# A change to a kernel

A Trainium2 kernel in Tile for eight cores. Each change is traced through the code before it is run; then its result is given, and at the end why.

## The inputs

The reference program's inputs, by name, type and shape, before any split over the cores:

~~~text
L0_attn_x: bfloat16 [8, 512, 128]
L0_ffn_gate_weight: bfloat16 [64, 128]
L0_ffn_e_bias: bfloat16 [64]
L0_ffn_w1: bfloat16 [64, 64, 128]
L0_ffn_w2: bfloat16 [64, 128, 64]
L0_ffn_w3: bfloat16 [64, 64, 128]
L0_ffn_shared_gate: bfloat16 [128, 128]
L0_ffn_shared_up: bfloat16 [128, 128]
L0_ffn_shared_down: bfloat16 [128, 128]
~~~

## The kernel

This version passes the check below.

~~~python
import ml_dtypes
import numpy as np
import concourse.bass as bass
from concourse import mybir
BF = mybir.dt.bfloat16
FP16 = mybir.dt.float16
F32 = mybir.dt.float32
ACT = mybir.ActivationFunctionType
ALU = mybir.AluOpType
AX = mybir.AxisListType
GROUPS = [list(range(8))]
def input_shard_spec():
    a = ("core_a", "core_b", "hbm")
    return {
        "L0_attn_x": (a, None, None),
        "L0_ffn_w1": (a, None, None),
        "L0_ffn_w2": (a, None, None),
        "L0_ffn_w3": (a, None, None),
    }
def kernel(tc, ins, outs):
    nc = tc.nc
    x, gate, ebias = ins["L0_attn_x"], ins["L0_ffn_gate_weight"], ins["L0_ffn_e_bias"]
    w1, w2, w3 = ins["L0_ffn_w1"], ins["L0_ffn_w2"], ins["L0_ffn_w3"]
    sg, su, sd = ins["L0_ffn_shared_gate"], ins["L0_ffn_shared_up"], ins["L0_ffn_shared_down"]
    out = outs[0]
    bf = ml_dtypes.bfloat16
    ident = np.eye(128, dtype=np.float32)
    c = np.arange(896)[None, :]
    ustep = (c - 384 >= np.arange(128)[:, None]).astype(np.float32)
    cb_np = np.concatenate([ustep, np.repeat(np.eye(128)[:, :64], 64, axis=1)], axis=1).astype(bf)
    p = np.arange(128)
    tiny = np.broadcast_to(-(np.arange(64) + 1) * 1e-20, (128, 64)).astype(np.float32)
    hmask = (p[:, None] // 8 == np.arange(16)[None, :]).astype(np.float32)
    ca_np = np.concatenate([ident.astype(bf), hmask.view(bf)], axis=1)
    cf_np = np.concatenate([tiny, ident], axis=1).astype(np.float32)
    lt_np = (np.arange(8)[None, :] < np.arange(8)[:, None]).astype(np.float32)
    ca_d = nc.inline_tensor(ca_np, name="ca_tab")
    cb_d = nc.inline_tensor(cb_np, name="cb_tab")
    cf_d = nc.inline_tensor(cf_np, name="cf_tab")
    lt_d = nc.inline_tensor(lt_np, name="lt_tab")
    wk_d = nc.dram_tensor("wk_dram", [64, 512], BF)
    from contextlib import ExitStack
    BANK = 2048
    NPE = 0
    with ExitStack() as es:
        cp = es.enter_context(tc.sbuf_pool(name="const", bufs=1))
        wp = es.enter_context(tc.sbuf_pool(name="work", bufs=2))
        pp = es.enter_context(tc.psum_pool(name="pp", bufs=1))
        def ptile(shape, dt, tag, bank, bufs=1):
            return pp.tile(shape, dt, name=tag, tag=tag, offset=bank * BANK, bufs=bufs)
        def rt(shape, dt=F32):
            return ptile(shape, dt, "rt", 7)
        nmh = cp.tile([128, 1], F32, name="nmh")
        nc.gpsimd.memset(nmh[:], -0.5)
        zero = cp.tile([128, 512], BF, name="zero")
        nc.vector.memset(zero[:], 0.0)
        def warm(n, width=512):
            pz = ptile([128, 512], F32, "po", 6)
            for _ in range(n):
                nc.tensor.matmul(pz[:, 0:width], zero[:, 0:128], zero[:, 0:width], start=True, stop=True)
        mean_w = cp.tile([128, 1], BF, name="mean_w")
        nc.gpsimd.memset(mean_w[:], 1.0 / 512)
        warm(5)
        ca = cp.tile([128, 160], BF, name="ca")
        nc.scalar.dma_start(out=ca[:], in_=ca_d[:, :])
        x_sb = cp.tile([128, 4, 128], BF, name="x_sb")
        nc.sync.dma_start(out=x_sb[:], in_=x[0].rearrange("(k p) d -> p k d", p=128))
        cf = cp.tile([128, 192], F32, name="cf")
        nc.sync.dma_start(out=cf[:], in_=cf_d[:, :])
        idb = ca[:, 0:128]
        hm = ca[:, 128:160].bitcast(F32)
        tiny_t, idf = cf[:, 0:64], cf[:, 64:192]
        graw = cp.tile([64, 128], BF, name="graw")
        nc.sync.dma_start(out=graw[:], in_=gate[:, :])
        w13raw = cp.tile([128, 2, 4, 128], BF, name="w13raw")
        w2raw = cp.tile([128, 8, 64], BF, name="w2raw")
        nc.sync.dma_start(out=w13raw[:, 0], in_=w1.rearrange("e f h -> (e f) h").rearrange("(q p) h -> p q h", p=128))
        nc.sync.dma_start(out=w13raw[:, 1], in_=w3.rearrange("e f h -> (e f) h").rearrange("(q p) h -> p q h", p=128))
        nc.sync.dma_start(out=w2raw[:], in_=w2.rearrange("e h f -> h e f"))
        eb_b = cp.tile([128, 64], BF, name="eb_b")
        nc.sync.dma_start(out=eb_b[:], in_=ebias[:].unsqueeze(0).broadcast_to([128, 64]))
        sraw = cp.tile([128, 3, 128], BF, name="sraw")
        nc.sync.dma_start(out=sraw[:, 0], in_=sg[:, :])
        nc.sync.dma_start(out=sraw[:, 1], in_=su[:, :])
        nc.sync.dma_start(out=sraw[:, 2], in_=sd[:, :])
        cb = cp.tile([128, 896], BF, name="cb")
        nc.sync.dma_start(out=cb[:], in_=cb_d[:, 0:896])
        ust = cb[:, 0:896]
        sel = cp.tile([64, 4096], BF, name="sel")
        nc.sync.dma_start(out=sel[:], in_=cb_d[0:64, 896:4992])
        pid = nc.sync.partition_id()
        lt = cp.tile([64, 8], F32, name="lt")
        nc.sync.dma_start(out=lt[:], in_=lt_d[bass.ds(pid, 1), :].broadcast_to([64, 8]))
        xT = cp.tile([128, 512], BF, name="xT")
        pts2 = [ptile([128, 256], BF, "tt", 4, 2) for _ in range(2)]
        for k in range(4):
            nc.tensor.transpose(pts2[k // 2][:, (k % 2) * 128 : (k % 2 + 1) * 128], x_sb[:, k], idb)
        pmu = rt([128, 1])
        for k in range(4):
            nc.tensor.matmul(pmu[:], x_sb[:, k], mean_w[:], start=(k == 0), stop=(k == 3))
        nc.vector.tensor_copy(xT[:, 0:256], pts2[0][:])
        nc.scalar.copy(xT[:, 256:512], pts2[1][:])
        xm = cp.tile([128, 4, 16, 128], BF, name="xm")
        def mask(eng, s, h):
            eng.tensor_scalar(xm[:, s, h], xT[:, s * 128 : (s + 1) * 128], hm[:, h : h + 1], None, ALU.mult)
        for h in range(2):
            mask(nc.vector, 0, h)
        warm(2)
        musum = cp.tile([128, 1], F32, name="musum")
        muf = cp.tile([128, 16], F32, name="muf")
        mub = cp.tile([128, 2, 16], BF, name="mub")
        nc.vector.tensor_copy(musum[:], pmu[:])
        nc.vector.tensor_scalar(muf[:], hm, musum[:], None, ALU.mult)
        nc.vector.tensor_copy(mub[:, 0], muf[:])
        nc.vector.tensor_tensor(mub[:, 1], muf[:], mub[:, 0], ALU.subtract)
        for h in range(2, 4):
            mask(nc.vector, 0, h)
        V = cp.tile([128, 64, 9], FP16, name="V")
        ck = cp.tile([128, 64], F32, name="ck")
        PE = {mybir.EngineType.PE}
        def prep_values():
            pkey = rt([128, 4, 16])
            for k in range(4):
                for c in range(2):
                    nc.tensor.matmul(pkey[:, k], xT[:, k * 128 : (k + 1) * 128], mub[:, c], start=(c == 0), stop=(c == 1))
            nc.scalar.activation(ck[:], pkey[:].rearrange("p k h -> p (k h)"), ACT.Exp, scale=-1.0)
            nc.vector.tensor_copy(V[:, :, 8], ck[:])
            nc.vector.tensor_tensor(
                V[:, :, 0:8],
                x_sb[:].rearrange("p k (h d) -> p (k h) d", d=8),
                ck[:].unsqueeze(2).broadcast_to([128, 64, 8]),
                ALU.mult,
            )
        wmine = cp.tile([128, 3, 512], BF, name="wmine")
        wall = cp.tile([128, 8, 3, 512], BF, name="wall")
        sT = cp.tile([128, 3, 128], BF, name="sT")
        gT = cp.tile([128, 64], F32, name="gT")
        ebp = cp.tile([128, 64], F32, name="ebp")
        def prep_weights():
            for m in range(3):
                ptw = rt([128, 512], BF)
                for q in range(4):
                    src = w13raw[:, m, q] if m < 2 else w2raw[:].rearrange("p e f -> p (e f)")[:, q * 128 : (q + 1) * 128]
                    nc.tensor.transpose(ptw[:, q * 128 : (q + 1) * 128], src, idb)
                    if q == 1:
                        yield
                nc.vector.tensor_copy(wmine[:, m], ptw[:])
                yield
            pts = rt([128, 512], BF)
            for m in range(3):
                nc.tensor.transpose(pts[:, m * 128 : (m + 1) * 128], sraw[:, m], idb)
            nc.tensor.transpose(pts[:, 384:448], graw[:], idb[0:64, 0:64])
            yield
            nc.vector.tensor_copy(sT[:], pts[:, 0:384].rearrange("p (a b) -> p a b", a=3))
            nc.vector.tensor_copy(gT[:], pts[:, 384:448])
            nc.vector.tensor_scalar(ebp[:], eb_b[:], 0.5, None, ALU.add)
            yield
            with tc.collective(replica_groups=GROUPS, shared_outs=[wall[:]], sems=1) as cc:
                (recv,) = cc.sems
                cc.remote_dma_broadcast_einops(
                    wall[:].rearrange("p r m f -> p r (m f)"),
                    wmine[:].rearrange("p m f -> p (m f)"),
                    remote_sem=recv,
                    repeat="R p f -> S p R f",
                )
                yield
                cc.wait_inc(recv, 16, acquire=[wall[:]])
            yield
        x1 = cp.tile([128, 4, 128], F32, name="x1")
        x1T = cp.tile([128, 512], BF, name="x1T")
        Msel = cp.tile([128, 4, 64], BF, name="Msel")
        wTs = cp.tile([64, 512], F32, name="wTs")
        estash = cp.tile([128, 6, 16, 128], BF, name="estash")
        stash_ix = {(1, 0): 0, (2, 0): 1, (3, 0): 2, (2, 1): 3, (3, 1): 4, (3, 2): 5}
        def ln_stats(src):
            st = wp.tile([128, 6], F32, name="st")
            nc.vector.bn_stats(st[:], src)
            mv = wp.tile([128, 2], F32, name="mv", bufs=3)
            nc.vector.bn_aggr(mv[:], st[:])
            ve = wp.tile([128, 1], F32, name="ve")
            rs = wp.tile([128, 1], F32, name="rs", bufs=3)
            nc.gpsimd.tensor_scalar(ve[:], mv[:, 1:2], 1.0, 1e-5, ALU.mult, ALU.add)
            nc.gpsimd.tensor_tensor(rs[:], ve[:], nmh[:], ALU.pow)
            return mv, rs
        def layernorm(dst, src):
            mv, rs = ln_stats(src)
            nc.vector.tensor_scalar(dst, src, mv[:, 0:1], rs[:], ALU.subtract, ALU.mult)
        units = [(s_, h0, nh) for s_, nh in ((0, 2), (1, 2), (2, 4), (3, 8)) for h0 in range(0, 16, nh)]
        def scores(s, h0, nh):
            nk = 4 - s
            w = nh * 128
            ps = ptile([128, 1024], F32, "S", 0, 2)
            for jj in range(nk):
                for c in range(0, w, 512):
                    c1 = min(w, c + 512)
                    nc.tensor.matmul(
                        ps[:, jj * w + c : jj * w + c1],
                        xT[:, (s + jj) * 128 : (s + jj + 1) * 128],
                        xm[:, s, h0 : h0 + nh].rearrange("p h t -> p (h t)")[:, c:c1],
                        start=True,
                        stop=True,
                    )
            es_t = wp.tile([128, 1024], BF, name="es_t", bufs=5)
            nc.scalar.activation(es_t[:, 0 : nk * w], ps[:, 0 : nk * w], ACT.Exp)
            return es_t
        def keep_transposed(s, h0, nh, es_t):
            nk = 4 - s
            if nk == 1:
                return
            ptt = ptile([128, nk - 1, nh, 128], BF, "tt", 4, 2)
            for jj in range(1, nk):
                for i in range(nh):
                    nc.tensor.transpose(ptt[:, jj - 1, i], es_t[:, (jj * nh + i) * 128 : (jj * nh + i + 1) * 128], idb)
            i0 = stash_ix[(s + 1, s)]
            nc.vector.tensor_copy(estash[:, i0 : i0 + nk - 1, h0 : h0 + nh], ptt[:])
        def pv(s, h0, nh, es_t, po):
            for i in range(nh):
                h = h0 + i
                for j in range(4):
                    lhs = (
                        es_t[:, ((j - s) * nh + i) * 128 : ((j - s) * nh + i + 1) * 128]
                        if j >= s
                        else estash[:, stash_ix[(s, j)], h]
                    )
                    nc.tensor.matmul(po[:, h], lhs, V[:, j * 16 + h], start=(j == 0), stop=(j == 3))
        def route(s, po):
            rc = wp.tile([128, 16], F32, name="rc")
            nc.vector.reciprocal(rc[:], po[:, :, 8])
            att = wp.tile([128, 128], F32, name="att")
            nc.vector.tensor_tensor(
                att[:].rearrange("p (h d) -> p h d", d=8),
                po[:, :, 0:8],
                rc[:].unsqueeze(2).broadcast_to([128, 16, 8]),
                ALU.mult,
            )
            yield 0
            ys = wp.tile([128, 128], F32, name="ys", bufs=3)
            nc.vector.tensor_tensor(ys[:], att[:], x_sb[:, s], ALU.add)
            mv, rs = ln_stats(ys[:])
            yield 1
            nc.vector.tensor_scalar(x1[:, s], ys[:], mv[:, 0:1], rs[:], ALU.subtract, ALU.mult)
            yield 2
            p1 = ptile([128, 128], F32, "po", 6) if s == 3 else rt([128, 128])
            nc.tensor.transpose(p1[:], x1[:, s], idf)
            yield 3
            x1Tf = wp.tile([128, 128], F32, name="x1Tf")
            if s >= 2:
                nc.scalar.copy(x1Tf[:], p1[:])
                nc.scalar.copy(x1T[:, s * 128 : (s + 1) * 128], p1[:])
            else:
                nc.vector.tensor_copy(x1Tf[:], p1[:])
                nc.gpsimd.tensor_copy(x1T[:, s * 128 : (s + 1) * 128], x1Tf[:])
            yield 4
            pl = rt([128, 64])
            nc.tensor.matmul(pl[:], x1Tf[:], gT[:], start=True, stop=True)
            th = wp.tile([128, 64], F32, name="th", bufs=3)
            nc.scalar.activation(th[:], pl[:], ACT.Tanh, scale=0.5)
            sc = wp.tile([128, 64], F32, name="sc", bufs=3)
            nc.gpsimd.tensor_scalar(sc[:], th[:], 0.5, 0.5, ALU.mult, ALU.add)
            yield 5
            sfc = wp.tile([128, 64], F32, name="sfc")
            nc.vector.scalar_tensor_tensor(sfc[:], th[:], 0.5, ebp[:], ALU.mult, ALU.add)
            m8 = wp.tile([128, 8, 8], F32, name="m8")
            for gidx in range(8):
                nc.vector.max(m8[:, gidx], sfc[:, gidx * 8 : (gidx + 1) * 8])
            gs = wp.tile([128, 8], F32, name="gs")
            nc.vector.tensor_tensor(gs[:], m8[:, :, 0], m8[:, :, 1], ALU.add)
            gm = wp.tile([128, 8], F32, name="gm")
            nc.vector.max(gm[:], gs[:])
            yield 6
            tmp = wp.tile([128, 64], F32, name="tmp", bufs=3)
            nc.vector.scalar_tensor_tensor(
                tmp[:].rearrange("p (a b) -> p a b", b=8),
                gs[:].unsqueeze(2).broadcast_to([128, 8, 8]),
                gm[:, 3:4],
                sfc[:].rearrange("p (a b) -> p a b", b=8),
                ALU.is_ge,
                ALU.mult,
            )
            nc.vector.tensor_tensor(tmp[:], tmp[:], tiny_t, ALU.add)
            t8 = wp.tile([128, 8], F32, name="t8", bufs=3)
            nc.vector.max(t8[:], tmp[:])
            nc.vector.tensor_scalar(Msel[:, s], tmp[:], t8[:, 7:8], None, ALU.is_ge)
            yield 7
            wu = wp.tile([128, 64], F32, name="wu", bufs=3)
            den = wp.tile([128, 1], F32, name="den")
            nc.vector.scalar_tensor_tensor(wu[:], tmp[:], t8[:, 7:8], sc[:], ALU.is_ge, ALU.mult, accum_out=den[:])
            nc.vector.tensor_scalar(den[:], den[:], 1e-20, 0.4, ALU.add, ALU.mult)
            nc.vector.reciprocal(den[:], den[:])
            (nc.gpsimd if s == 0 else nc.vector).tensor_scalar(wu[:], wu[:], den[:], None, ALU.mult)
            yield 8
            pw = rt([64, 128])
            nc.tensor.transpose(pw[:], wu[:], idf)
            yield 9
            nc.scalar.copy(wTs[:, s * 128 : (s + 1) * 128], pw[:])
            yield 10
        prs = cp.tile([128, 17, 2, 512], BF, name="prs")
        def wtile(j, m):
            return sT[:, m] if j == 32 else wall[:, j // 4, m, (j % 4) * 128 : (j % 4 + 1) * 128]
        def ffn_in(q, t, pool):
            n = (t * 16 + q) % 3
            pgu = ptile([128, 2, 2, 256], F32, "S", 0, 2) if n < 2 else ptile([128, 2, 2, 256], F32, "X", 4)
            tok = slice(256 * t, 256 * t + 256)
            k = 2 if q < 16 else 1
            for m in range(2):
                for i in range(k):
                    nc.tensor.matmul(pgu[:, m, i], wtile(2 * q + i, m), x1T[:, tok], start=True, stop=True)
            sl = wp.tile([128, 2, 256], BF, name="sl", bufs=4)
            nc.scalar.activation(sl[:, 0:k], pgu[:, 0, 0:k], ACT.Silu)
            if q < 16 and pool:
                ub = wp.tile([128, 2, 256], BF, name="ub", bufs=3)
                nc.scalar.copy(ub[:], pgu[:, 1])
                nc.gpsimd.tensor_tensor(prs[:, q, :, tok], ub[:], sl[:], ALU.mult)
            else:
                nc.vector.tensor_tensor(prs[:, q, 0:k, tok], pgu[:, 1, 0:k], sl[:, 0:k], ALU.mult)
        pws = prep_weights()
        R = {}
        plan = {8: [0], 10: [0], 11: [0], 12: [0], 13: [0], 14: [0], 15: [0], 16: [1], 17: [1, 0], 18: [1], 19: [1, 1], 20: [1, 2], 21: [1, 2]}
        mixed = {mybir.EngineType.PE, mybir.EngineType.Activation, mybir.EngineType.DVE, mybir.EngineType.Pool}
        with tc.manual_schedule(engines=mixed):
            ets = {0: scores(*units[0])}
            prep_values()
            ets[1] = scores(*units[1])
            warm(2)
            po = {}
            for n in range(len(units) + 1):
                if n < 6:
                    for h in range(2 * n + 4, 2 * n + 6):
                        mask(nc.vector, 0, h)
                if n < 12:
                    for h in range(4 * n, 4 * n + 4):
                        mask(nc.gpsimd, 1 + h // 16, h % 16)
                if n + 2 < len(units):
                    ets[n + 2] = scores(*units[n + 2])
                if n < 1:
                    warm(1)
                if n < len(units):
                    keep_transposed(*units[n], ets[n])
                if n > 0:
                    u = units[n - 1]
                    if u[1] == 0:
                        po[u[0]] = ptile([128, 16, 9], F32, "po", 6)
                    pv(*u, ets.pop(n - 1), po[u[0]])
                    if n == len(units) or units[n][0] != u[0]:
                        R[u[0]] = route(u[0], po[u[0]])
                        next(R[u[0]])
                for b in plan.get(n, []):
                    next(R[b])
                if 2 <= n < 11 or n == 21:
                    next(pws)
            nxt = iter([(q, t) for t in range(2) for q in range(17)])
            def ffn(k=1, pool=None):
                for _ in range(k):
                    ffn_in(*next(nxt), pool)
            next(R[2])
            next(R[3])
            next(R[2])
            next(R[2])
            ffn(1, True)
            next(R[2])
            next(R[3])
            next(R[3])
            ffn(1, True)
            next(R[2])
            next(R[3])
            next(R[3])
            ffn(2, True)
            next(R[3])
            next(R[3])
            ffn(1, True)
            pc = ptile([64, 512], F32, "pc", 6)
            for s in range(4):
                nc.tensor.matmul(pc[:], Msel[:, s], ust[:, 384 - 128 * s : 896 - 128 * s], start=(s == 0), stop=(s == 3))
            cmine = cp.tile([64, 1], F32, name="cmine")
            nc.vector.tensor_copy(cmine[:], pc[:, 511:512])
            call = cp.tile([64, 8, 1], F32, name="call")
            with tc.collective(replica_groups=GROUPS, shared_outs=[call[:]], sems=1) as cc:
                (recv,) = cc.sems
                cc.remote_dma_broadcast_einops(call[:], cmine[:], remote_sem=recv, repeat="R p f -> S p R f")
                next(R[1])
                next(R[2])
                next(R[3])
                ffn(1, False)
                for b in range(4):
                    next(R[b])
                    next(R[b])
                ffn(1, False)
                cc.wait_inc(recv, 16, acquire=[call[:]])
            ffn(1, False)
        cl = cp.tile([64, 8], F32, name="cl")
        nc.vector.tensor_tensor(cl[:], call[:].rearrange("p r f -> p (r f)"), lt[:], ALU.mult)
        thr = cp.tile([64, 1], F32, name="thr")
        nc.vector.reduce_sum(thr[:], cl[:], axis=AX.X)
        nc.vector.tensor_scalar(thr[:], thr[:], -1.0, 128.5, ALU.mult, ALU.add)
        wk = cp.tile([64, 512], BF, name="wk")
        nc.vector.scalar_tensor_tensor(wk[:], pc[:], thr[:], wTs[:], ALU.is_le, ALU.mult)
        nc.sync.dma_start(out=wk_d[:, :], in_=wk[:])
        wbc = cp.tile([128, 32, 512], BF, name="wbc")
        for t in range(2):
            for q in range(NPE // 2, 16, 5):
                q1 = min(16, q + 5)
                for h in range(2):
                    nc.sync.dma_start(
                        out=wbc[64 * h : 64 * h + 64, 2 * q : 2 * q1, 256 * t : 256 * t + 256],
                        in_=wk_d[4 * q : 4 * q1, 256 * t : 256 * t + 256]
                        .rearrange("(j e) t -> e j t", e=2)[h]
                        .unsqueeze(0)
                        .broadcast_to([64, 2 * (q1 - q), 256]),
                    )
        for q, t in nxt:
            ffn_in(q, t, q % 4 == 1)
        for q in range(NPE // 2):
            pb_ = ptile([128, 2, 512], F32, "S", 0, 2)
            for i in range(2):
                j = 2 * q + i
                nc.tensor.matmul(pb_[:, i], sel[:, j * 128 : (j + 1) * 128], wk[:], start=True, stop=True)
            nc.scalar.copy(wbc[:, 2 * q : 2 * q + 2], pb_[:])
        fin = cp.tile([128, 4, 128], BF, name="fin")
        every = cp.tile([128, 8, 2, 256], BF, name="every")
        for t in range(2):
            pacc = ptile([128, 2, 128], F32, "pacc", 6, 2)
            nc.tensor.matmul(pacc[:].rearrange("p a b -> p (a b)"), zero[:, 0:128], zero[:, 0:256], start=True, stop=False, skip_group_check=True)
            for q in [16] + list(range(16)):
                if q < 16:
                    pw_ = wp.tile([128, 2, 256], BF, name="pwt", bufs=4)
                    eng = nc.gpsimd if q % 4 == 3 else nc.vector
                    eng.tensor_tensor(
                        pw_[:], prs[:, q, :, 256 * t : 256 * t + 256], wbc[:, 2 * q : 2 * q + 2, 256 * t : 256 * t + 256], ALU.mult
                    )
                for i in range(2 if q < 16 else 1):
                    for s in range(2):
                        lhs = pw_[:, i, s * 128 : (s + 1) * 128] if q < 16 else prs[:, 16, 0, 256 * t + s * 128 : 256 * t + (s + 1) * 128]
                        nc.tensor.matmul(pacc[:, s], lhs, wtile(2 * q + i, 2), start=False, stop=(q == 15 and i == 1), skip_group_check=True)
            for s in range(2):
                y2 = wp.tile([128, 128], F32, name="y2")
                nc.vector.tensor_tensor(y2[:], pacc[:, s], x1[:, 2 * t + s], ALU.add)
                layernorm(fin[:, 2 * t + s], y2[:])
            with tc.collective(replica_groups=GROUPS, shared_outs=[every[:, :, t]], sems=1) as cc:
                (recv,) = cc.sems
                cc.remote_dma_broadcast_einops(
                    every[:, :, t],
                    fin[:, 2 * t : 2 * t + 2].rearrange("p a b -> p (a b)"),
                    remote_sem=recv,
                    repeat="R p f -> S p R f",
                )
                cc.wait_inc(recv, 16, acquire=[every[:, :, t]])
            for s in range(2):
                (nc.sync if s == 0 else nc.scalar).dma_start(
                    out=out.rearrange("r (k p) d -> k p r d", p=128)[2 * t + s],
                    in_=every[:, :, t, s * 128 : (s + 1) * 128],
                )
~~~

## The check

Each version is built for the chip and then run in the instruction-level simulator with its race detector on. The run must end, and the outputs must be finite and agree with the reference within bounds. A version can fail by a data race, a semaphore race, a deadlock, NaN or inf, wrong values, a read of memory that it has not written, or a refusal by the build. The simulator fills memory that was never written with NaN and refuses most reads of bytes that still belong to an earlier tile. Tile gives a tile its slot at its first write; tiles of one tag take their slots in the order in which the code first writes them, while other ready work may be reordered; a deadlock over slots is found when the kernel is built.

## Change 1, to the kernel above

~~~diff
--- before.py
+++ after.py
@@ -113,7 +113,7 @@
         nc.vector.tensor_scalar(muf[:], hm, musum[:], None, ALU.mult)
         nc.vector.tensor_copy(mub[:, 0], muf[:])
         nc.vector.tensor_tensor(mub[:, 1], muf[:], mub[:, 0], ALU.subtract)
-        for h in range(2, 4):
+        for h in range(2, 8):
             mask(nc.vector, 0, h)
         V = cp.tile([128, 64, 9], FP16, name="V")
         ck = cp.tile([128, 64], F32, name="ck")
@@ -298,7 +298,7 @@
         def wtile(j, m):
             return sT[:, m] if j == 32 else wall[:, j // 4, m, (j % 4) * 128 : (j % 4 + 1) * 128]
         def ffn_in(q, t, pool):
-            n = (t * 16 + q) % 3
+            n = (t * 16 + q + 2) % 3
             pgu = ptile([128, 2, 2, 256], F32, "S", 0, 2) if n < 2 else ptile([128, 2, 2, 256], F32, "X", 4)
             tok = slice(256 * t, 256 * t + 256)
             k = 2 if q < 16 else 1
@@ -315,7 +315,12 @@
                 nc.vector.tensor_tensor(prs[:, q, 0:k, tok], pgu[:, 1, 0:k], sl[:, 0:k], ALU.mult)
         pws = prep_weights()
         R = {}
-        plan = {8: [0], 10: [0], 11: [0], 12: [0], 13: [0], 14: [0], 15: [0], 16: [1], 17: [1, 0], 18: [1], 19: [1, 1], 20: [1, 2], 21: [1, 2]}
+        pre = {10: [0], 11: [0], 18: [1], 19: [1], 22: [2]}
+        plan = {8: [0], 10: [0], 11: [0], 12: [0], 13: [0], 14: [0], 16: [1], 18: [1], 19: [1], 20: [2, 1], 21: [1], 22: [2]}
+        nxt = iter([(q, t) for t in range(2) for q in range(17)])
+        def ffn(k=1, pool=None):
+            for _ in range(k):
+                ffn_in(*next(nxt), pool)
         mixed = {mybir.EngineType.PE, mybir.EngineType.Activation, mybir.EngineType.DVE, mybir.EngineType.Pool}
         with tc.manual_schedule(engines=mixed):
             ets = {0: scores(*units[0])}
@@ -324,18 +329,27 @@
             warm(2)
             po = {}
             for n in range(len(units) + 1):
-                if n < 6:
-                    for h in range(2 * n + 4, 2 * n + 6):
-                        mask(nc.vector, 0, h)
-                if n < 12:
-                    for h in range(4 * n, 4 * n + 4):
-                        mask(nc.gpsimd, 1 + h // 16, h % 16)
+                if n < 8:
+                    for h in (2 * n, 2 * n + 1):
+                        nc.gpsimd.tensor_scalar(
+                            xm[:, 2:4, h], xT[:, 256:512].rearrange("p (s t) -> p s t", s=2), hm[:, h : h + 1], None, ALU.mult
+                        )
+                for b in pre.get(n, []):
+                    next(R[b])
                 if n + 2 < len(units):
                     ets[n + 2] = scores(*units[n + 2])
                 if n < 1:
                     warm(1)
                 if n < len(units):
                     keep_transposed(*units[n], ets[n])
+                if n < 2:
+                    for h in range(8 + 4 * n, 12 + 4 * n):
+                        mask(nc.vector, 0, h)
+                elif n < 8:
+                    for h in range((n - 2) * 3, min(16, (n - 1) * 3)):
+                        mask(nc.vector, 1, h)
+                if n >= 21:
+                    ffn(1, True)
                 if n > 0:
                     u = units[n - 1]
                     if u[1] == 0:
@@ -348,14 +362,11 @@
                     next(R[b])
                 if 2 <= n < 11 or n == 21:
                     next(pws)
-            nxt = iter([(q, t) for t in range(2) for q in range(17)])
-            def ffn(k=1, pool=None):
-                for _ in range(k):
-                    ffn_in(*next(nxt), pool)
-            next(R[2])
             next(R[3])
             next(R[2])
             next(R[2])
+            next(R[3])
+            next(R[3])
             ffn(1, True)
             next(R[2])
             next(R[3])
@@ -363,9 +374,7 @@
             ffn(1, True)
             next(R[2])
             next(R[3])
-            next(R[3])
-            ffn(2, True)
-            next(R[3])
+            ffn(1, True)
             next(R[3])
             ffn(1, True)
             pc = ptile([64, 512], F32, "pc", 6)
~~~

### Trace

1. Hunks in order.
 - (a) Slot 0 of `xm` is masked for heads 2..7 on VectorE before the loop.
 - (b) `ffn_in` picks its PSUM tag by `(t * 16 + q + 2) % 3`: "S" (banks 0-3) or "X" (banks 4-5).
 - (c) New `pre` dict and rewritten `plan` drive the `R[b]` generators; `nxt` and `ffn` are defined earlier.
 - (d) In the loop, GpSimd masks `xm[:, 2:4, h]` for n < 8, and `pre` steps run before the scores.
 - (e) VectorE masks slots 0 and 1 after `keep_transposed`; `ffn(1, True)` runs at n >= 21 before `pv`.
 - (f) After the loop, one `next(R[2])` goes, `next(R[3])` calls move, and `ffn` counts drop.

2. Are masks written before the scores that read them? Units 0-7 are s=0 in pairs, 8-15 s=1 in pairs, 16-19 s=2 in fours, 20-21 s=3 in eights. Iteration n scores unit n+2.
 - Slot 0: heads 0-7 before the loop, 8-11 at n=0, 12-15 at n=1. Unit 4 (heads 8, 9) is scored at n=2, unit 6 (heads 12, 13) at n=4.
 - Slot 1: n=2 writes 0-2, n=3 3-5, n=4 6-8, n=5 9-11, n=6 12-14, n=7 15. Unit 8 (heads 0, 1) is scored at n=6 and unit 15 (heads 14, 15) at n=13.
 - Slots 2 and 3: n=0..7 write heads 2n, 2n+1; unit 16 is scored at n=14.
 Every head is covered before its read.

3. Is the GpSimd mask legal? Output `xm[:, 2:4, h]` is [128, 2, 128]. Input `xT[:, 256:512]` viewed as p s t is [128, 2, 128], with s=0 the columns 256-383 that slot 2 needs and s=1 the columns 384-511 for slot 3. All operands are in SBUF, so the Trainium skill's PSUM page, which bars GpSimd from PSUM, is not engaged. Shapes agree.

4. Do the generators run the right number of steps? `route` has yields 0 to 10.
 - R[0]: made at n=8 (0), plan 8 gives 1, pre 10 gives 2, plan 10 gives 3, pre 11 gives 4, plan 11 gives 5, then 12, 13, 14 give 6, 7, 8; the final loop gives 9, 10.
 - R[1]: made at n=16 (0), 1; pre 18 gives 2, plan 18 gives 3, pre 19 gives 4, plan 19 gives 5, n=20 gives 6, n=21 gives 7; then 8, 9, 10.
 - R[2]: made at n=20 (0), plan 20 gives 1, pre 22 gives 2, plan 22 gives 3; after the loop 4, 5, 6, 7, then 8, 9, 10.
 - R[3]: made at n=22 (0); after the loop 1, 2, 3, 4, 5, 6, 7, then 8, 9, 10. The unshown line between the last two hunks is the unchanged `next(R[3])`, which supplies step 5.
 `Msel` for all s precedes `pc`. No StopIteration arises.

5. `gT` and `ebp`: `prep_weights` is advanced at n=2..10 and at n=21. Its yields are six for the m loop, a 7th after the `pts` transposes, an 8th after the `sT`, `gT` and `ebp` copies, a 9th after the broadcast, a 10th after `cc.wait_inc`. So n=8 reaches 7, n=9 reaches 8, n=10 reaches 9. R[0] uses `gT` going to 5 at n=11 and `ebp` going to 6 at n=12, both after n=9. On "rt", `pts` is read at n=9 and `p1` of R[0] is first written at n=10; the one slot turns over in code order.

6. PSUM of the early `ffn` calls. The first call is (0, 0): (0+0+2) % 3 = 2, so "X", banks 4-5, shared with "tt". The last "tt" tile is unit 19's at n=19, since s=3 returns at `if nk == 1`. The second call is (1, 0): 3 % 3 = 0, so "S"; the last scores, unit 21, were issued at n=19 and read by their Exp. `x1T[:, 0:256]` needs R[0] step 4 (n=11) and R[1] step 4 (n=19). These are in place by n=21.

7. What about the weights the first `ffn` reads? `wtile(0, m)` and `wtile(1, m)` for m=0, 1 are `wall[:, 0, m, 0:128]` and `wall[:, 0, m, 128:256]`. `wall` is filled by `cc.remote_dma_broadcast_einops(wall[:]..., remote_sem=recv, ...)` from eight cores, and its arrival is only established by `cc.wait_inc(recv, 16, acquire=[wall[:]])`. By step 5 that line is the 10th advance, made at n=21 by `if 2 <= n < 11 or n == 21: next(pws)`.
 That `next(pws)` stands at the end of the iteration, whereas `if n >= 21: ffn(1, True)` stands before `pv` in the same iteration. So at n=21 the four matmuls of pair q=0 are issued while the collective is still open and before the acquire.

8. Does anything else order that read after the arrival? The matmuls depend on `x1T` and the "X" slot, both local. The send of n=10 is local and says nothing of another core's write; slot r=0 is written by core 0, a remote core for seven of the eight. The Trainium skill's DMA page makes the full completion semaphore the proof that data has landed, and `recv` is waited on nowhere earlier. Program order on TensorE cannot help, since the block is hand-ordered and the wait comes later. In the passing version the first `ffn` came after the loop, hence after the n=21 acquire; the move upward, with `next(pws)` left in place, removes that cover.

9. How does it show? About eleven iterations separate the send at n=10 from the read, so the bytes have probably landed in simulated time and values may well be right. The read is nevertheless unordered with the remote writes on any schedule, which a race detector reports. If a core's write were late, the read would meet NaN-filled memory instead. A builder check on a shared output read before its acquire is also conceivable; the printed lines do not show one. The second call, at n=22, follows the acquire and is covered.

10. Remaining: `(t * 16 + q + 2) % 3` gives (16, 0) and (0, 1) the same residue 0, so both take "S" with two slots, which is harmless. SBUF does not grow. The removed `ffn(2, True)` becomes one call and two calls enter the loop, so six precede the next stage instead of five; `nxt` is drained later by the plain loop, which takes the rest.

11. Weighing: masks, generators, PSUM tags and shapes close. The one fault is the q=0 read of `wall` at n=21 ahead of `cc.wait_inc(recv, 16, acquire=[wall[:]])`, present on every schedule. The forecast is a data race between the remote broadcast writes and the TensorE reads; a read of unwritten bytes is the less likely form.

Verdict before the run: it fails with a data race (chance of passing: 4 in 100).

### Result

The version failed with a data race.

~~~text
concourse.bass_interp.WorkerRaceCondition: Worker process crashed during simulation: 1 (exit code 1), 2 (exit code 1), 3 (exit code 1), 5 (exit code 1), 6 (exit code 1), 7 (exit code 1)
Worker 1 raised bass_rust.RaceCondition: Multi-core race on wall_178: prior op issued by core 0, current op issued by core 0 (detected on core 0)
READ(wall_178) without proper synchronization with prior op WRITE(wall_178) that updates collective_0_88 to 12, but this READ only waited on collective_0_88 >= 0.
Prior Instruction I-543 :  PL RemoteDMABroadcastHostgenTriggerAnt wait:S[monotonic_255]>=R[Pool_monotonic_255_cnt] out=[dt.bfloat16@wall_178_set:[[12288, 128], [1, 12288]]] in=[dt.bfloat16@wmine_177_set:[[1536, 128], [1, 1536]]] contiguous_bytes=3072 remote_sem=101 remote_sem_name=collective_0_88 local_sem_update=SyncUpdate(sync_type='semaphore', id=118, ant_name='DMAHOSTGEN1_88', update_mode='sem-add-imm', update_value=16, update_reg=None) src_stride_d=0 src_stride_i=262144 src_stride_j=0 dst_stride_s=3072 dst_stride_i=262144 dst_stride_j=0 dim_i=128 dim_j=1 dst_shared=False cce=0 cce_dtype=0 [cut]
Current Instruction I-2360 :  PE Ldweights wait:S[DMAHOSTGEN0_88]>=16 in=[dt.bfloat16@wall_178_set:[[12288, 128], [1, 128]]] tile_size=(128, 128) tile_position=(0, 0)  layer=timed_kernel
Prior Instruction Traceback:
File "kernel.py", line 364, in kernel
next(pws)
File "kernel.py", line 160, in prep_weights
cc.remote_dma_broadcast_einops(
~~~

## Trying a fix

Step 7 found this fault. The READ is Ldweights I-2360 on `wall_178`, waiting on `collective_0_88 >= 0`. The WRITE is broadcast I-543, which updates it to 12. Its printed line is cut. A repair can put the n=21 `next(pws)` before that iteration's `ffn`.

~~~diff
--- before.py
+++ after.py
@@ -349,4 +349,6 @@
                     for h in range((n - 2) * 3, min(16, (n - 1) * 3)):
                         mask(nc.vector, 1, h)
+                if n == 21:
+                    next(pws)
                 if n >= 21:
                     ffn(1, True)
@@ -361,5 +363,5 @@
                 for b in plan.get(n, []):
                     next(R[b])
-                if 2 <= n < 11 or n == 21:
+                if 2 <= n < 11:
                     next(pws)
             next(R[3])
~~~

The tenth advance now declares 16 on `recv` before pair q=0 loads `wall`, so both early `ffn` calls wait for all eight senders. The advance count stays ten and no space is added. The wait now also stands in front of `pv` of unit 20 on TensorE, but the sends come from n=10 and depend on nothing later. The slots of "rt", "wu", "S" and "X" recount without a cycle. A hidden second race is the remaining risk. Chance of passing: 90 in 100.

The patched version passed the check.

The run confirms that the early loads of `wall` now wait for the announced count; it was not run on a chip. The patch cures the fault and keeps both early `ffn` calls. The `wall` loads of pair q=0 now wait on TensorE ahead of `pv` of unit 20; the declaration itself holds no engine.

## Why change 1 failed

`cc.wait_inc` here runs nothing itself; it makes this core's later reads and writes of the buffers in `acquire=` wait for the count, not earlier ones. In change 1 the q=0 loads came before that declaration, so they waited for no count. Before the change every `ffn` stood after the loop, so all of them came after the tenth advance of `prep_weights`.

A chip could be harmed too, though this was not run. The Trainium skill's DMA page takes only the full count as proof that data landed, and no other printed wait orders a peer's late write, so the loads could take bytes that are not yet the weights.

The trace in hindsight. The forecast was right. Steps 7 and 8 decided it, and both hold. Recounted: ten yields, nine advances for n=2 to 10, and 11 iterations between send and read; R[0] to R[3] each end at step 10, and six `ffn` calls precede `pc`. The result settles step 9's doubt whether the unordered read is reported as a race or as unwritten memory: it is a race. Step 9's idea of a builder check on a shared read was a guess, and none fired first. Step 4 used a line left out of the diff, but the base kernel prints it. The patched version passed with the same masks, plan and PSUM tags, so no second fault showed behind the first.

To carry over. When a consumer of a collective's shared buffer is moved earlier in a hand-scheduled loop, count the generator advances and check that the `cc.wait_inc` naming that buffer in `acquire=` is still reached before the first read, also within the same iteration.
